# A change to a kernel

A Trainium2 kernel in raw Bass. Each change is traced through the code before it is run; then its result is given, and at the end why.

## The inputs

From the reference program:

~~~python
kernel_name = 'mk_prb_d2_jaxref_r8_49e8df'
~~~

The reference program's inputs, by name, type and shape:

~~~text
L0_attn_x: float32 [16, 256, 128]
L0_attn_Wqkv: float32 [384, 128]
L0_attn_Wout: float32 [128, 128]
L0_ffn_wg: float32 [128, 8]
L0_ffn_W: float32 [8, 128, 128]
L0_ffn_b: float32 [8, 128]
L1_attn_Wqkv: float32 [384, 128]
L1_attn_bqkv: float32 [384]
L1_attn_Wout: float32 [128, 128]
L1_attn_bout: float32 [128]
L1_attn_Wgate: float32 [128, 128]
L1_attn_bgate: float32 [128]
L1_attn_pos_bias: float32 [38, 16]
L1_ffn_gate_w: float32 [128, 8]
L1_ffn_gate_b: float32 [8]
L1_ffn_w1: float32 [8, 128, 512]
L1_ffn_b1: float32 [8, 512]
L1_ffn_w2: float32 [8, 512, 128]
L1_ffn_b2: float32 [8, 128]
L1_ffn_ws1: float32 [128, 512]
L1_ffn_bs1: float32 [512]
L1_ffn_ws2: float32 [512, 128]
L1_ffn_bs2: float32 [128]
~~~

## The kernel

This version passes the check below. Parts that the changes do not touch are left out, as marked.

~~~python
from contextlib import ExitStack
import concourse.bass as bass
from concourse import mybir
F32 = mybir.dt.float32
BF16 = mybir.dt.bfloat16
I32 = mybir.dt.int32
ALU = mybir.AluOpType
ACT = mybir.ActivationFunctionType
AX = mybir.AxisListType
P = 128
B, T, D = 16, 256, 128
H, DK = 16, 8
NT = B * T // P
ST = 4
NS = NT // ST
SC = ST * P
E = 8
CAP = B * T // E
TERMS = 6
PLACES = {"q": ((0, 3, 1), (4, 2, 1), (3, 1, 1)), "k": ((1, 3, 2), (2, 2, 2), (0, 1, 1))}
HROWS = 48
# ... lines 22 to 25 left out
BLK = 64
# ... lines 27 to 34 left out
TOTAL = 2 * B
# ... lines 36 to 40 left out
SLOTS = 2 * P
BLOCKS = 2 * B * T // SLOTS + E
# ... lines 43 to 47 left out
def build(nc, x, wqkv0, wout0, wg0, w_exp0, b_exp0, wqkv1, bqkv1, wout1, bout1, wgate1, bgate1, pos_bias,
# ... lines 49 to 52 left out
    x_slots = nc.dram_tensor("x_slots", (BLOCKS * SLOTS, D), F32, kind="Internal").ap()
    y_slots0 = nc.dram_tensor("y_slots0", (B * T, D), F32, kind="Internal").ap()
    y_slots = nc.dram_tensor("y_slots", (BLOCKS * SLOTS, D), F32, kind="Internal").ap()
    ctx = ExitStack()
    with ctx:
        def sb(name, shape, dt=F32):
            return ctx.enter_context(nc.sbuf_tensor(name, shape, dt))
        def sem(name):
            return ctx.enter_context(nc.semaphore(name))
# ... lines 62 to 86 left out
        at, block_bufs = 2 * TW, {}
# ... lines 88 to 97 left out
        steps16 = sb("steps16", [P, B * T // SLOTS])
# ... lines 99 to 112 left out
        xstat = sb("xstat", [P, SC])
        wraw = xstat[:].rearrange("p (c n) -> p c n", c=4)
# ... lines 115 to 120 left out
        many = spare[:, BLOCKS * E:BLOCKS * E + E * (B * T // SLOTS)].rearrange("p (e n) -> p e n", e=E)
        routes = sb("routes", [P, 3 * NT * E])
        rt = [routes[:, i * NT * E:(i + 1) * NT * E].rearrange("p (t e) -> p t e", e=E) for i in range(3)]
        rt += [xstat[:, i * NT * E:(i + 1) * NT * E].rearrange("p (t e) -> p t e", e=E) for i in range(2)]
# ... lines 125 to 163 left out
        psB = ctx.enter_context(nc.psum_tensor("psB", [P, 512], F32))
        x_first, x_second, x_rest, x_last = sem("x_first"), sem("x_second"), sem("x_rest"), sem("x_last")
        w_in, wt_ps, wt_done, consts = sem("w_in"), sem("wt_ps"), sem("wt_done"), sem("consts")
        stat_done, mom_done, var_done, pow_done = sem("stat_done"), sem("mom_done"), sem("var_done"), sem("pow_done")
        newt, xn_done, xn_turned, xnT_done = sem("newt"), sem("xn_done"), sem("xn_turned"), sem("xnT_done")
        q_ps, k_ps, v_ps = sem("q_ps"), sem("k_ps"), sem("v_ps")
        hi_done, rest_done, mid_done, lo_done = sem("hi_done"), sem("rest_done"), sem("mid_done"), sem("lo_done")
        v_out, logits_out = sem("v_out"), sem("logits_out")
        scratch_in = sem("scratch_in")
        qk_in = [sem(f"qk_in{u}") for u in range(2)]
        scored, exp_done, clipped, weighed = sem("scored"), sem("exp_done"), sem("clipped"), sem("weighed")
        heads_turned, divided_done, ungated_done = sem("heads_turned"), sem("divided_done"), sem("ungated_done")
        rden_done, heads_done, out_ps, x_done = sem("rden_done"), sem("heads_done"), sem("out_ps"), sem("x_done")
        stored = [sem("stored0"), sem("stored1")]
        masks_done, ones_done = sem("masks_done"), sem("ones_done")
        late_in, later_in, wt1_ps, wt1_done = sem("late_in"), sem("later_in"), sem("wt1_ps"), sem("wt1_done")
        lines_done, lines_in = sem("lines_done"), sem("lines_in")
        key_table_in, query_table_in, pos_in = sem("key_table_in"), sem("query_table_in"), sem("pos_in")
# ... lines 182 to 187 stand in the diff
        ranked, maxed, neg_done, negT_ps, negT_done = sem("ranked"), sem("maxed"), sem("neg_done"), sem("negT_ps"), sem("negT_done")
        neg_step, lined, bias_added = sem("neg_step"), sem("lined"), sem("bias_added")
        combined, bias_step = sem("combined"), sem("bias_step")
        ONEHOT_AT, SHIFTED_AT, PLACED_AT, BOTH_AT, SECOND_AT, PLACED1_AT = 6, 7, 16, 38, 39, 46
        WT1 = 5
        LATE, LATER = 11, 16
        biased = sem("biased")
        slots_done, table_done = sem("slots_done"), sem("table_done")
        spare_in, slots_in = sem("spare_in"), sem("slots_in")
        x_in, w2_in, y_stored, picked_in = ([sem(f"{n}{u}") for u in range(2)] for n in ("x_in", "w2_in", "y_stored", "picked_in"))
        xb_turned, xb_done, b1_done, hidb_ps = sem("xb_turned"), sem("xb_done"), sem("b1_done"), sem("hidb_ps")
        gelub_done, yb_ps, yb_done, summed = sem("gelub_done"), sem("yb_ps"), sem("yb_done"), sem("summed")
        first_added = sem("first_added")
        slots0_done, slots0_in, b0_in = sem("slots0_done"), sem("slots0_in"), sem("b0_in")
        x0_in = [sem(f"x0_in{u}") for u in range(2)]
        y0_stored = [sem(f"y0_stored{u}") for u in range(2)]
        x0_turned, x0_done, y0_ps, y0_done = sem("x0_turned"), sem("x0_done"), sem("y0_ps"), sem("y0_done")
        logits_ps, normal_at = sem("logits_ps"), sem("normal_at")
# ... lines 206 to 234 left out
        def _(sp):
# ... lines 236 to 238 left out
            sp.dma_start(wraw[:, 3, :], wout0).then_inc(w_in, 16)
            sp.dma_start(wv0[:, P:P + E], wg0).then_inc(w_in, 16)
            sp.dma_start(X[:, ST:2 * ST, :], x_tiles[:, ST:2 * ST, :]).then_inc(x_second, 16)
            sp.dma_start(X[:, 2 * ST:4 * ST, :], x_tiles[:, 2 * ST:4 * ST, :]).then_inc(x_rest, 16)
            layer = [0]
            def late(dst, src):
                sp.dma_start(dst, src).then_inc(late_in, 16)
            def later(dst, src):
                sp.dma_start(dst, src).then_inc(later_in, 16)
            late(wraw1[:, 0:3, :], wqkv1.rearrange("(c p) d -> p c d", p=P))
            late(wraw1[:, 3, :], wout1)
            late(wraw1[:, 4, :], wgate1)
            for i in range(2):
                late(acc[i][:], w_exp0[4 * i:4 * i + 4].rearrange("e f h -> f e h"))
            late(brow[0:E * HC, :], b1.rearrange("e (c p) -> (e c) p", p=P))
            late(brow[E * HC:E * HC + HC, :], bs1.rearrange("(c p) -> c p", p=P))
            for c in range(2):
                sp.dma_start(brow[E * HC + HC + c:E * HC + HC + c + 1, :].rearrange("c (a d n) -> c a d n", a=2, d=DK),
                             bqkv1[c * P:(c + 1) * P].rearrange("(c n a d) -> c a d n", c=1, n=PAIRS, a=2),
# ... lines 258 to 263 stand in the diff
                    sp.wait_ge(done, 2 * step + n + 1)
                    first, copies, stride = PLACES[w][i]
                    for h2 in range(2):
                        sp.dma_start(bass.AP(tensor=scr.tensor,
                                             offset=scr.offset + (P * (step % 2) + BLK * h2 + DK * first) * PAIRS * SC,
                                             ap=[[SC, BLK], [DK * stride * PAIRS * SC, copies], [1, SC]]),
                                     bass.AP(tensor=parts[w][:].tensor,
                                             offset=parts[w][BLK * h2:BLK * (h2 + 1), i, :].offset,
                                             ap=[[3 * SC, BLK], [0, copies], [1, SC]])).then_inc(scratch_in, 16)
                sp.wait_ge(scratch_in, 192 * (step + 1))
            def load(step):
                if step >= 2:
                    sp.wait_ge(scored, 2 * UNITS * (step - 1))
                else:
                    sp.wait_ge(consts, 5)
                for scr, to in ((scr_q, qs), (scr_k, ks)):
                    for h2 in range(2):
                        rows = slice(BLK * h2, BLK * h2 + HROWS)
                        sp.dma_start(to[step % 2][rows].rearrange("r a t -> r (a t)"), scr[step % 2, rows, :]).then_inc(qk_in[step % 2], 16)
            def load_maxima(m):
                sp.wait_ge(negT_done, m + 1)
                n = m + B
                for h2 in range(2):
                    at = BLK * h2 + HROWS
                    sp.dma_start(qs[n // 2 % 2][at:at + 3, :, n % 2 * T:(n % 2 + 1) * T], mT[:, h2, :]).then_inc(m_in, 16)
            def load_table(to, a, heads_at, done):
                for u, h2 in enumerate(heads_at):
                    sp.dma_start(to[BLK * u:BLK * (u + 1)],
                                 bass.AP(tensor=scr_line.tensor, offset=scr_line.offset + (a * H + h2) * LINE,
                                         ap=[[1, BLK], [2 * LINE, PAIRS], [1, T]])).then_inc(done, 16)
            spread(0)
            load(0)
# ... lines 296 to 305 stand in the diff
            later(bias_g[:], gate_b.rearrange("(a n) -> a n", a=1).to_broadcast([P, E]))
            later(wv1[:, P:P + E], gate_w)
            later(ws1_sb[:], ws1)
            later(ws2_sb[:], ws2.rearrange("(c p) n -> p c n", p=P))
            for t in range(ST):
                later(bdiag1[E * t:E * (t + 1), t, :], b2)
                later(bdiag1[4 * E:4 * E + 1, t, :], bs2.rearrange("(a n) -> a n", a=1))
                later(bdiag1[4 * E + 1:4 * E + 2, t, :], bout1.rearrange("(a n) -> a n", a=1))
# ... lines 314 to 327 stand in the diff
            steps(body)
            layer[0] = 1
            spread(NS)
            load(NS)
            spread(NS + 1)
            load(NS + 1)
            load_maxima(0)
            def body1(s, first, last):
                n = 2 * s
                if s + 2 < 2 * NS:
                    spread(s + 2)
                load_maxima(n + 1 - B)
                if not last:
                    load_maxima(n + 2 - B)
                if s + 2 < 2 * NS:
                    load(s + 2)
                rows = (BLOCKS * SLOTS - B * T) // 2
                if s - NS < 2:
                    fill_slots(B * T + (s - NS) * rows, rows)
            steps(body1, NS)
            def load_block(j, u):
# ... lines 349 to 351 left out
                sp.dma_start(block_bufs["x", u].rearrange("p (a d) -> p a d", a=2),
                             x_slots[bass.ds(j * SLOTS, SLOTS), :].rearrange("(a p) d -> p a d", p=P)).then_inc(x_in[u], 16)
# ... lines 354 to 391 left out
        def _(pool):
# ... lines 393 to 406 left out
            pool.iota(token[:], pattern=[[P, NT]], base=B * T, channel_multiplier=1, allow_small_or_imprecise_dtypes=True)
            pool.iota(steps16[:], pattern=[[SLOTS, B * T // SLOTS]], base=0, channel_multiplier=0,
# ... lines 409 to 415 left out
            def low(step):
                for n, w in enumerate("qk"):
                    pool.wait_ge(rest_done, 2 * step + n + 1)
                    pool.tensor_copy(parts[w][:, 1, :], rest[w][:]).then_inc(mid_done, 1)
                    pool.wait_ge(mid_done, 2 * step + n + 1)
                    pool.tensor_tensor(parts[w][:, 2, :], rest[w][:], parts[w][:, 1, :], ALU.subtract).then_inc(lo_done, 1)
            def constant_rows(u):
                return pool.memset(ks[u][:].rearrange("p a t -> p (a t)").bitcast(F32), TWO_ONES)
            def clear_values(u):
                pool.memset(vals[u][:, :, :, 0:2 * DK], 0.0)
                return pool.memset(vals[u][:, :, :, 2 * DK + 2:VW], 0.0)
            pool.wait_ge(consts, 4)
            power(0)
            pool.wait_ge(normal_at, 1)
            constant_rows(0)
            power(1)
            constant_rows(1).then_inc(consts, 1)
            clear_values(0)
            clear_values(1).then_inc(consts, 1)
            low(0)
            power(2)
            clear_values(2)
            clear_values(3).then_inc(consts, 1)
# ... lines 439 to 445 stand in the diff
            def scatter0(start, end):
                if start == 0:
                    pool.wait_ge(xn_done, NS)
                    pool.wait_ge(slots0_done, 1)
                    pool.wait_ge(spare_in, 32)
                for t in range(start, end):
                    pool.indirect_dma_start(x_slots, bass.IndirectOffsetOnAxis(ap=slots0_at[:, t:t + 1], axis=0),
                                            XN[:, t, :], None).then_inc(slots0_in, 16)
            def load_expert(e):
                u = e % 2
                if e >= 2:
                    pool.wait_ge(x0_turned, e - 1)
                pool.dma_start(x0[u].rearrange("p (a d) -> p a d", d=D),
                               x_slots[e * CAP:(e + 1) * CAP, :].rearrange("(a p) d -> p a d", p=P)).then_inc(x0_in[u], 16)
            def store_expert(e):
                u = e % 2
                pool.wait_ge(y0_done, e + 1)
                pool.dma_start(y_slots0[e * CAP:(e + 1) * CAP, :].rearrange("(a p) d -> p a d", p=P),
                               y0[u].rearrange("p (a d) -> p a d", d=D)).then_inc(y0_stored[u], 16)
            def gather0(at):
                if at == 0:
                    for u in range(2):
                        pool.wait_ge(y0_stored[u], 16 * E // 2)
                if at >= 2:
                    pool.wait_ge(streamed, at - 1)
                for t in range(ST):
                    pool.indirect_dma_start(acc[at % 2][:, t, :], None, y_slots0,
                                            bass.IndirectOffsetOnAxis(ap=slots0_from[:, at * ST + t:at * ST + t + 1], axis=0))\
                        .then_inc(yg_in[at % 2], 16)
            def body(s, first, last):
# ... lines 476 to 495 stand in the diff
            steps(body)
            for e in range(2, E):
                load_expert(e)
                store_expert(e - 2)
            store_expert(E - 2)
            store_expert(E - 1)
            gather0(0)
            gather0(1)
            power(NS)
            gather0(2)
            low(NS)
            power(NS + 1)
            gather0(3)
            low(NS + 1)
            power(NS + 2)
            gather0(4)
            def scatter1(start, end):
                if start == 0:
                    pool.wait_ge(xn_done, 2 * NS)
                    pool.wait_ge(spare_in, 64)
                    pool.wait_ge(slots_done, 1)
                for t in range(start, end):
                    for k in range(2):
                        pool.indirect_dma_start(x_slots, bass.IndirectOffsetOnAxis(ap=slots_at[:, k, t:t + 1], axis=0),
                                                XN[:, t, :], None).then_inc(slots_in, 16)
            def body1(s, first, last):
                at = s - NS
                if s + 2 < 2 * NS:
                    low(s + 2)
# ... lines 525 to 543 left out
        def _(dve):
# ... lines 545 to 547 left out
            def moments_of(step):
# ... lines 549 to 556 left out
                if tiles.stop == (step % NS + 1) * ST:
                    dve.wait_ge(mom_done, (step + 1) * ST)
                    dve.tensor_scalar(var_eps[:, tiles], moments[:, tiles, 1], EPS, None, ALU.add).then_inc(var_done, 1)
            def normalise(step):
# ... lines 561 to 566 left out
                dve.tensor_scalar(newton[:, tiles], newton[:, tiles], -0.5, 1.5, ALU.mult, ALU.add).then_inc(newt, 1)
# ... lines 568 to 574 left out
            def split(step):
                for n, (w, ps) in enumerate((("q", psA), ("k", psB))):
                    dve.wait_ge(hi_done, 2 * step + n + 1)
                    if layer[0]:
                        dve.scalar_tensor_tensor(out=rest[w][:], in0=ps[:], scalar=bqkg[:, n:n + 1], in1=parts[w][:, 0, :],
                                                 op0=ALU.add, op1=ALU.subtract).then_inc(rest_done, 1)
# ... lines 581 to 591 left out
            def finish(u, n):
# ... lines 593 to 603 left out
                if layer[0]:
                    dve.transpose(ungated, turned).then_inc(ungated_done, 1)
                    dve.wait_ge(ungated_done, n + 1 - B)
                    dve.wait_ge(eg_out, n // 2 - NS + 1)
                    dve.wait_ge(out_ps, n)
                    dve.scalar_tensor_tensor(out=heads[:], in0=ungated, scalar=bcol[:, E * HC + HC + 3:E * HC + HC + 4],
                                             in1=eg[n // 2 % 3][:, u * T:(u + 1) * T], op0=ALU.add, op1=ALU.mult).then_inc(heads_done, 1)
# ... lines 611 to 614 left out
            def add_out(n):
                dve.wait_ge(out_ps, n + 1)
                ps = psB if n % 2 else psA
                dst = X[:, 2 * (n % B):2 * (n % B) + 2, :]
                dve.tensor_tensor(dst, dst, ps[:, 0:2 * D].rearrange("p (t d) -> p t d", t=2), ALU.add).then_inc(x_done, 1)
# ... lines 620 to 629 left out
            for u in range(VB):
                for h2 in range(2):
                    rows = slice(BLK * h2, BLK * (h2 + 1))
                    for h in range(2):
                        dve.memset(vals[u][rows, :, :, 2 * DK + h:2 * DK + h + 1], float(h == h2))
            dve.wait_ge(masks_done, 1)
            for h2 in range(2):
                rows = slice(BLK * h2, BLK * (h2 + 1))
                last = dve.tensor_copy(two_ident[rows, :], ident[rows, rows])
# ... lines 639 to 656 left out
            for h2 in range(2):
                rows = slice(BLK * h2, BLK * (h2 + 1))
                for _, at in PAIR_BLOCKS:
                    last = dve.tensor_copy(cap[rows, at:at + BLK], triangle[rows, rows])
            last.then_inc(cap_done, 1)
            dve.wait_ge(cap_done, 2)
            normalise(2)
            split(1)
            count, where = [0], [0, 0]
            def link(instruction):
                count[0] += 1
                instruction.then_inc(routing, 1)
                dve.wait_ge(routing, count[0])
            def wide3(t):
                return spread_over(t, [[NT, P], [1, NT], [0, E]])
            def first_of(onehot, top, logits):
                ranks = spread_over(rank8, [[E, P], [0, NT], [1, E]])
                link(dve.tensor_tensor(onehot, logits, wide3(top), ALU.is_equal))
# ... lines 675 to 682 stand in the diff
                k = 1
                while k < NT:
# ... lines 685 to 693 stand in the diff
                    last = dve.transpose(acc[r][:].rearrange("p t d -> p (t d)"), ps[:])
                last.then_inc(logits_out, 1)
                dve.wait_ge(logits_out, layer[0] + 1)
            def half_logits(r):
                return acc[r][:].rearrange("p t (a e) -> p (t a) e", e=32)[:, :, 0:E]
            def choose0():
                dve.wait_ge(wt1_ps, 4)
                for r in range(2):
                    last = dve.tensor_copy(logit0[:, NT // 2 * r:NT // 2 * (r + 1), :], half_logits(r))
                link(last)
                link(dve.tensor_reduce(out=rs[0][:], in_=logit0[:], axis=AX.X, op=ALU.max))
                first_of(rt[0], rs[0], logit0[:])
                assert count[0] == ONEHOT_AT
                link(dve.tensor_tensor(rt[1], logit0[:], wide3(rs[0]), ALU.subtract))
                assert count[0] == SHIFTED_AT
            def weights0():
                dve.wait_ge(route_exp, 1)
# ... lines 711 to 717 stand in the diff
                link(dve.tensor_scalar(rt[a], rt[b], float(CAP), None, ALU.is_lt))
                link(dve.tensor_tensor(rt[0], rt[a], rt[0], ALU.mult))
                link(dve.tensor_reduce(out=kept[:], in_=rt[0], axis=AX.X, op=ALU.add))
                link(dve.tensor_tensor(rt[b], rt[b], spread_over(slot0_of, [[E, P], [0, NT], [1, E]]), ALU.add))
                link(dve.tensor_tensor(rt[b], rt[b], rt[0], ALU.mult))
                link(dve.tensor_reduce(out=rs[0][:], in_=rt[b], axis=AX.X, op=ALU.add))
                dve.tensor_copy(slots0_from[:], rs[0][:])
                dve.tensor_tensor(gate0[:], kept[:], rs[2][:], ALU.mult)
                link(dve.tensor_scalar(rs[1][:], kept[:], -1.0, 1.0, ALU.mult, ALU.add))
                link(dve.tensor_tensor(rs[1][:], rs[1][:], token[:], ALU.mult))
                link(dve.tensor_tensor(rs[0][:], rs[0][:], rs[1][:], ALU.add))
                dve.tensor_copy(slots0_at[:], rs[0][:]).then_inc(slots0_done, 1)
            def add_bias0(e):
                if e == 0:
                    dve.wait_ge(b0_in, 16)
                u = e % 2
                dve.wait_ge(y0_ps, e + 1)
                if e >= 2:
                    dve.wait_ge(y0_stored[u], 16 * (e // 2))
                dve.tensor_tensor(y0[u].rearrange("p (t d) -> p t d", d=D), psN[e % 4 < 2][:].rearrange("p (t d) -> p t d", d=D),
                                  bass.AP(tensor=b0_all.tensor, offset=b0_all.offset + e * D, ap=[b0_all.ap[0], [0, ST], [1, D]]),
                                  ALU.add).then_inc(y0_done, 1)
            def stream(at):
                dve.wait_ge(yg_in[at % 2], 64 * (at // 2 + 1))
                for t in range(ST):
                    tile = X[:, at * ST + t, :]
                    last = dve.scalar_tensor_tensor(out=tile, in0=acc[at % 2][:, t, :], scalar=gate0[:, at * ST + t:at * ST + t + 1],
                                                    in1=tile, op0=ALU.mult, op1=ALU.add)
                last.then_inc(streamed, 1)
                dve.wait_ge(streamed, at + 1)
            def body(s, first, last):
# ... lines 749 to 802 left out
            add_out(B - 2)
            finish(1, B - 1)
            layer[0] = 1
            def add_bias(n, i):
                dve.wait_ge(scored, UNITS * n + i + 1)
                dve.wait_ge(weighed, weighed_by(n - 1, i))
                if i == 4:
# ... lines 810 to 812 left out
                    last = [dve.tensor_tensor(to[:, h], ps[:, h], table[:, h], ALU.add) for h in range(2)][-1]
                else:
                    to = probs[i].rearrange("p (w c) -> p w c", w=2)
                    for b, at in PAIR_BLOCKS:
                        width = T - BLK * b
                        p0 = pair_of(i, 0)
                        last = dve.tensor_tensor(to[:, :, at:at + width], psS[1][:, :, at:at + width],
                                                 key_table[:, p0:p0 + 3:2, 0:width], ALU.add)
# ... lines 821 to 849 left out
            add_out(B - 1)
# ... lines 851 to 858 left out
            moments_of(NS + 2)
            normalise(NS + 2)
            dve.wait_ge(key_done, 1)
            def choose_first():
                dve.wait_ge(later_in, 16 * LATER)
                for r in range(2):
                    last = dve.tensor_tensor(logit0[:, NT // 2 * r:NT // 2 * (r + 1), :], half_logits(r),
                                             spread_over(bias_g, [[E, P], [0, NT // 2], [1, E]]), ALU.add)
                link(last)
                link(dve.tensor_reduce(out=rs[0][:], in_=logit0[:], axis=AX.X, op=ALU.max))
                first_of(rt[0], rs[0], logit0[:])
            def choose_second():
                link(dve.scalar_tensor_tensor(out=rt[1].rearrange("p t e -> p (t e)"), in0=rt[0].rearrange("p t e -> p (t e)"),
                                              scalar=-1e38, in1=logit0[:].rearrange("p t e -> p (t e)"), op0=ALU.mult, op1=ALU.add))
                link(dve.tensor_reduce(out=rs[1][:], in_=rt[1], axis=AX.X, op=ALU.max))
                first_of(rt[2], rs[1], rt[1])
            def choose_both():
                link(dve.tensor_tensor(rt[1], rt[0], rt[2], ALU.add))
                assert count[0] == BOTH_AT
# ... lines 878 to 884 stand in the diff
                M = B * T // SLOTS
                link(dve.tensor_tensor(many, spread_over(filled, [[E, P], [1, E], [0, M]]),
                                       spread_over(steps16, [[M, P], [0, E], [1, M]]), ALU.is_gt))
                link(dve.tensor_reduce(out=n_blocks[:], in_=many, axis=AX.X, op=ALU.add))
                link(dve.tensor_copy(ends[1][:], n_blocks[:]))
                c, d, k = 1, 0, 1
                while k < E:
                    dve.tensor_copy(ends[d][:, 0:k], ends[c][:, 0:k])
                    link(dve.tensor_tensor(ends[d][:, k:E], ends[c][:, k:E], ends[c][:, 0:E - k], ALU.add))
                    c, d, k = d, c, 2 * k
                assert c == 0
            def slots1():
                link(dve.tensor_tensor(slot0[:], ends[0][:], n_blocks[:], ALU.subtract))
                link(dve.tensor_scalar(slot0[:], slot0[:], float(SLOTS), None, ALU.mult))
                link(dve.tensor_tensor(rt[3], rt[3], spread_over(slot0, [[E, P], [0, NT], [1, E]]), ALU.add))
                for k, (onehot, at) in enumerate(((rt[0], rs[0]), (rt[2], rs[3]))):
                    link(dve.tensor_tensor(rt[4], rt[3], onehot, ALU.mult))
                    link(dve.tensor_reduce(out=at[:], in_=rt[4], axis=AX.X, op=ALU.add))
                    last = dve.tensor_copy(slots_at[:, k, :], at[:])
                last.then_inc(slots_done, 1)
            def blocks():
                link(dve.tensor_tensor(passed, spread_over(numbers, [[BLOCKS, P], [1, BLOCKS], [0, E]]),
                                       spread_over(ends[0], [[E, P], [0, BLOCKS], [1, E]]), ALU.is_ge))
                link(dve.tensor_reduce(out=block_e[:], in_=passed, axis=AX.X, op=ALU.add))
                link(dve.tensor_scalar(block_e[:], block_e[:], float(E - 1), None, ALU.min))
                dve.tensor_copy(block_at[:], block_e[:]).then_inc(table_done, 1)
            def weights1():
                dve.wait_ge(route_exp, 2)
                link(dve.tensor_scalar(rs[0][:], rs[1][:], 1.0, None, ALU.add))
                link(dve.reciprocal(rs[2][:], rs[0][:]))
                link(dve.tensor_tensor(rs[1][:], rs[1][:], rs[2][:], ALU.mult))
                link(dve.tensor_tensor(rt[0], rt[0], wide3(rs[2]), ALU.mult))
                link(dve.tensor_tensor(rt[2], rt[2], wide3(rs[1]), ALU.mult))
                dve.tensor_tensor(comb[:, 0:NT, :], rt[0], rt[2], ALU.add).then_inc(comb_done, 1)
            def body1(s, first, last):
                n = 2 * s
                at = s - NS
                for u in range(2):
                    ranks = not (last and u)
                    m = n + u + 1 - B
# ... lines 925 to 936 left out
                    if not (first and u == 0):
# ... lines 938 to 954 left out
                    if not (first and u == 0):
# ... lines 956 to 973 left out
            def shared(s):
                stream = X[:, bass.ds(s * ST, ST), :]
                dve.wait_ge(bias_ps, s + 1)
                dve.tensor_tensor(stream, psA[:].rearrange("p (t d) -> p t d", t=ST), stream, ALU.add).then_inc(bias_added, 1)
# ... lines 978 to 980 left out
                dve.tensor_tensor(stream, psN[0][:].rearrange("p (t d) -> p t d", t=ST), stream, ALU.add).then_inc(y_used, 1)
            def take_tokens(j, u):
                dve.wait_ge(xb_turned, j + 1)
                dve.tensor_copy(block_bufs["xT", u], (psB if u else psA)[:, 0:SLOTS]).then_inc(xb_done, 1)
# ... lines 985 to 1014 left out
            def combine(s, pair, u):
# ... lines 1016 to 1018 left out
                for k in range(2):
                    for t in range(ST):
# ... lines 1021 to 1024 left out
                        done = dve.scalar_tensor_tensor(out=acc[u][:, t, :],
                                                        in0=picked[:, bass.ds(s * ST + t, 1), k, :].rearrange("p a d -> p (a d)"),
                                                        scalar=rs[2 - k][:, bass.ds(s * ST + t, 1)], in1=before,
                                                        op0=ALU.mult, op1=ALU.add)
# ... lines 1029 to 1044 left out
        def _(act):
            act.wait_ge(wt_ps, 1)
            for c in range(2):
                act.activation(wT0[:, c, :].rearrange("p (a d n) -> p n a d", a=2, d=DK),
                               psA[:, c * P:(c + 1) * P].rearrange("p (n a d) -> p n a d", n=PAIRS, a=2), ACT.Copy)
            act.activation(wT0[:, 2:4, :].rearrange("p c d -> p (c d)"), psA[:, 2 * P:4 * P], ACT.Copy).then_inc(wt_done, 1)
            act.wait_ge(wt_done, 1)
            act.wait_ge(w_in, 48)
            act.activation(wv0[:, 0:P].rearrange("p (a n d) -> p a n d", a=2, n=PAIRS),
                           wT0[:, 2, :].rearrange("p (n a d) -> p a n d", a=2, n=PAIRS), ACT.Copy).then_inc(wt_done, 1)
            def turn(step):
                act.wait_ge(xn_turned, step + 1)
                act.activation(normal_T(step), psA[:], ACT.Copy).then_inc(xnT_done, 1)
# ... lines 1058 to 1064 left out
            def project(step, first):
                if not first:
# ... lines 1067 to 1070 left out
                else:
                    act.activation(parts["q"][:, 0, :], psA[:], ACT.Copy).then_inc(hi_done, 1)
                act.wait_ge(k_ps, step + 1)
                if layer[0]:
                    act.activation(parts["k"][:, 0, :], psB[:], ACT.Identity, bias=bqkg[:, 1:2]).then_inc(hi_done, 1)
                else:
                    act.activation(parts["k"][:, 0, :], psB[:], ACT.Copy).then_inc(hi_done, 1)
            def values_out(step):
                for u, ps in enumerate((psB, psA) if layer[0] else (psA, psB)):
# ... lines 1080 to 1085 left out
                    for h2 in range(2):
                        rows = slice(BLK * h2, BLK * (h2 + 1))
                        at = vals[n % VB][rows, :, :, DK * h2:DK * (h2 + 1)]
                        last = act.activation(at, ps[rows, 0:T].rearrange("p (b a d) -> p b a d", b=NB, d=DK), ACT.Copy)
                    last.then_inc(v_out, 1)
            def take_expert(e):
# ... lines 1092 to 1094 left out
                act.activation(x0T[e % 2], (psA if e % 4 < 2 else psB)[:], ACT.Copy).then_inc(x0_done, 1)
# ... lines 1096 to 1109 left out
            act.activation(w0T[:, 0:4, :].rearrange("p c d -> p (c d)"), psA[:], ACT.Copy).then_inc(wt1_done, 1)
            act.wait_ge(wt1_ps, 2)
            act.activation(w0T[:, 4:8, :].rearrange("p c d -> p (c d)"), psB[:], ACT.Copy).then_inc(wt1_done, 1)
            normalise(2)
            act.wait_ge(wt1_ps, 3)
            for c in range(2):
                act.activation(wT1[:, c, :].rearrange("p (a d n) -> p n a d", a=2, d=DK),
                               psA[:, c * P:(c + 1) * P].rearrange("p (n a d) -> p n a d", n=PAIRS, a=2), ACT.Copy,
                               scale=1.0 if c else SCALE)
            act.activation(wT1[:, 2, :], psA[:, 2 * P:3 * P], ACT.Copy)
            act.activation(wT1[:, 3, :], psA[:, 3 * P:4 * P], ACT.Copy, scale=0.5).then_inc(wt1_done, 1)
            act.activation(wv1[:, 0:P].rearrange("p (a n d) -> p a n d", a=2, n=PAIRS),
                           psA[:, 2 * P:3 * P].rearrange("p (n a d) -> p a n d", a=2, n=PAIRS), ACT.Copy).then_inc(wt1_done, 1)
            act.wait_ge(wt1_ps, 4)
            act.activation(wT1[:, 4, :], psB[:, 0:P], ACT.Copy)
            nb = E * HC + HC
            act.activation(bcol[:], psB[:, P:P + nb + 4], ACT.Copy)
            act.activation(bqkg[:, 0:1], psB[:, P + nb:P + nb + 1], ACT.Copy, scale=SCALE)
            act.activation(bqkg[:, 1:2], psB[:, P + nb + 1:P + nb + 2], ACT.Copy)
            act.activation(bqkg[:, 2:3], psB[:, P + nb + 2:P + nb + 3], ACT.Copy, scale=0.5).then_inc(wt1_done, 1)
            project(1, False)
            turn(2)
            def copy_key_table():
                act.wait_ge(key_table_in, 32)
                act.activation(key_table, backward(turned_key), ACT.Copy).then_inc(key_done, 1)
            def raise_query_table(h2):
                act.wait_ge(key_done, 1)
                act.wait_ge(query_table_in, 32 * (h2 + 1))
                act.activation(query_parts[:, h2], backward(turned_query), ACT.Copy).then_inc(query_high, 1)
            def body(s, first, last):
                n = 2 * s
                e = AT_ONCE * (s - FIRST_EXPERTS)
                exps(n, 0)
                if s == 0:
                    normalise(3)
                if s == 1:
                    normalise(6)
                if s == 2:
                    act.wait_ge(routing, SHIFTED_AT)
                    act.activation(rt[1], rt[1], ACT.Exp).then_inc(route_exp, 1)
# ... lines 1150 to 1155 stand in the diff
                exps(n, 2)
                if s == 1:
                    turn(6)
                if s == 2:
                    raise_query_table(1)
                if 0 <= e < E:
                    take_expert(e)
                exps(n, 3)
                if s == 1:
                    turn(7)
                if s + 2 < NS:
                    project(s + 2, False)
                exps(n, 4)
                if s == 1:
                    copy_key_table()
                if 0 <= e < E:
                    take_expert(e + 1)
                exps(n + 1, 0)
                exps(n + 1, 1)
# ... lines 1175 to 1192 left out
            def combT_out(n):
# ... lines 1194 to 1196 left out
                act.activation(combT[0:4 * E, :], psA[0:4 * E, 0:P], ACT.Copy).then_inc(combT_done, 1)
# ... lines 1198 to 1204 left out
            def maxima_out(m):
# ... lines 1206 to 1208 left out
                ps = psB if m % 2 == 0 else psA
                act.activation(mT[:].rearrange("r h (b i) -> r h b i", b=NB),
                               ps[0:3 * PAIRS, :].rearrange("r (b h i) -> r h b i", b=NB, h=2), ACT.Copy).then_inc(negT_done, 1)
            def exps1(n, i):
                act.wait_ge(biased, UNITS * (n - B) + i + 1)
# ... lines 1214 to 1224 left out
            def body1(s, first, last):
# ... lines 1226 to 1241 left out
                if at == 4:
                    act.wait_ge(routing, SECOND_AT)
                    act.activation(rs[1][:], rs[1][:], ACT.Exp).then_inc(route_exp, 1)
                maxima_out(n + 1 - B)
# ... lines 1246 to 1252 left out
                if not last:
                    maxima_out(n + 2 - B)
# ... lines 1255 to 1282 left out
        def _(pe):
# ... lines 1284 to 1293 left out
            def project(step):
# ... lines 1295 to 1297 left out
                pe.matmul(psB[:], w[:, 1, :], normal_T(step), start=True, stop=True).then_inc(k_ps, 1)
# ... lines 1299 to 1305 left out
            def logits(wv):
                for r, ps in enumerate((psA, psB)):
# ... lines 1308 to 1313 left out
            def values(step):
                for u, ps in ((0, psA), (1, psB)):
# ... lines 1316 to 1321 left out
            def score_unit(n, i, ps, rows, done):
# ... lines 1323 to 1330 left out
                for w, p, b, at in cells:
                    width = T - BLK * b
                    for h2 in range(2):
                        r = BLK * h2
                        last = pe.matmul(ps[r:r + BLK, w, at:at + width], kb[r:r + rows, p, t0 + BLK * b:t0 + BLK * (b + 1)],
                                         qb[r:r + rows, p, t0 + BLK * b:t0 + T], start=(w not in begun), stop=True, skip_group_check=True)
                    begun.add(w)
# ... lines 1338 to 1369 left out
            def out_project(u, n):
                pe.wait_ge(heads_done, n + 1)
                ps = psB if u else psA
# ... lines 1373 to 1389 left out
            for e in range(4):
                last = pe.transpose(psB[:, e * P:(e + 1) * P], acc[1][:, e, :], ident[:])
# ... lines 1392 to 1397 left out
            pe.transpose(psB[:, 0:P], wraw1[:, 4, :], ident[:])
            nb = E * HC + HC + 4
            pe.transpose(psB[:, P:P + nb], brow, ident[0:nb, 0:nb]).then_inc(wt1_ps, 1)
# ... lines 1401 to 1406 left out
            def count_tokens(chosen):
                flat = chosen.rearrange("p t e -> p (t e)")
                pe.matmul(psB[:, 0:NT * E], upper[:], flat, start=True, stop=True)
                pe.matmul(psB[:, NT * E:2 * NT * E], ones_sq[:], flat, start=True, stop=True).then_inc(loc_ps, 1)
            def turn_expert(e):
                ps = psA if e % 4 < 2 else psB
# ... lines 1413 to 1423 left out
            def body(s, first, last):
# ... lines 1425 to 1430 left out
                if s == 2:
                    pe.wait_ge(routing, ONEHOT_AT)
                    count_tokens(rt[0])
# ... lines 1434 to 1446 left out
                values_read(n + 2)
                if n:
                    pe.wait_ge(x_done, n - 1)
                if s == 1:
                    pe.wait_ge(xnT_done, 6)
                    turn(6)
                if experts:
                    turn_expert(e)
                score(n, 3)
                if s == 1:
                    pe.wait_ge(xnT_done, 7)
                    turn(7)
                if e > 0:
                    pe.wait_ge(y0_done, e)
                weigh(n, 0)
                if s + 2 < NS:
                    if s == 0:
                        pe.wait_ge(xnT_done, 4)
# ... lines 1465 to 1471 stand in the diff
                score(n, 4)
                if n:
                    pe.wait_ge(rest_done, 2 * min(s + 2, NS - 1) + 2)
                    out_project(1, n - 1)
                if experts:
                    pe.wait_ge(heads_done, n)
                    expert(e)
                    pe.wait_ge(rest_done, 2 * min(s + 2, NS - 1) + 1)
                    turn_expert(e + 1)
                score(n + 1, 0)
                weigh(n, 1)
                score(n + 1, 1)
                if experts:
                    pe.wait_ge(y0_done, e + 1)
                    expert(e + 1)
                weigh(n, 2)
                score(n + 1, 2)
                if not last:
                    if experts:
# ... lines 1491 to 1516 left out
            weigh(B - 1, 1)
            weigh(B - 1, 2)
            layer[0] = 1
            def score1(n, i):
                c = UNITS * n + i
                if i == 0:
                    pe.wait_ge(m_in, 32 * (n - B + 1))
                if c == UNITS * B:
                    pe.wait_ge(exp_done, c)
                else:
                    pe.wait_ge(biased, c - UNITS * B)
                score_unit(n, i, psS[1], HROWS + 3, scored)
            def rank(m, i):
                n = m + B
                if i == 0:
                    pe.wait_ge(qk_in[n // 2 % 2], 64 * (n // 4 + 1))
                if m == 0 and i == 0:
                    pe.wait_ge(exp_done, UNITS * B)
# ... lines 1535 to 1561 left out
            def turn_maxima(m):
                pe.wait_ge(neg_done, m + 1)
                n = m + B
                if m:
                    pe.wait_ge(negT_done, m)
                ps = psB if m % 2 == 0 else psA
# ... lines 1568 to 1581 left out
            def values1(step):
                for u, ps in ((0, psB), (1, psA)):
# ... lines 1584 to 1590 left out
            pe.wait_ge(x_done, B - 1)
# ... lines 1592 to 1598 left out
            out_project(1, B - 1)
            layer[0] = 1
            pe.wait_ge(x_done, B)
            values1(NS)
            values_read(B + 2)
# ... lines 1604 to 1609 left out
            def body1(s, first, last):
                n = 2 * s
                m = n - B
                rank(m + 1, 0)
                at = s - NS
                if not first:
# ... lines 1616 to 1627 left out
                if not first:
# ... lines 1629 to 1642 left out
                if not first:
# ... lines 1644 to 1667 left out
                if at == 4:
                    pe.wait_ge(x_done, n)
                    pe.wait_ge(routing, BOTH_AT)
                    count_tokens(rt[1])
# ... lines 1672 to 1684 left out
                if at == 4:
                    pe.wait_ge(routing, PLACED1_AT)
# ... lines 1687 to 1709 left out
            def turn_block(j, u, pair):
                pe.wait_ge(x_in[u], 32 * (pair + 1))
                ps = psB if u else psA
# ... lines 1713 to 1758 left out
def kernel(**inputs):
# ... lines 1760 to 1768 left out
    args.append(nc.dram_tensor("out_x", (B, T, D), F32, kind="ExternalOutput").ap())
# ... lines 1770 to 1772 left out
~~~

## The check

Each version is built for the chip and then run in the instruction-level simulator with its race detector on. The run must end, and the outputs must be finite and agree with the reference within bounds. A version can fail by a data race, a semaphore race, a deadlock, NaN or inf, wrong values, a read of memory that it has not written, or a refusal by the build. The simulator fills memory that was never written with NaN and refuses most reads of bytes that still belong to an earlier tile.

## Change 1, to the kernel above

~~~diff
--- before.py
+++ after.py
@@ -182,6 +182,7 @@
         key_done, query_high, query_low = sem("key_done"), sem("query_high"), sem("query_low")
         cap_done, m_in = sem("cap_done"), sem("m_in")
         routing, loc_ps, route_exp, comb_done = sem("routing"), sem("loc_ps"), sem("route_exp"), sem("comb_done")
+        counts_out = sem("counts_out")
         comb_s_done, combT_ps, combT_done = sem("comb_s_done"), sem("combT_ps"), sem("combT_done")
         bias_ps = sem("bias_ps")
         gate_ps, gate_read, eg_out = sem("gate_ps"), sem("gate_read"), sem("eg_out")
@@ -258,6 +259,11 @@
                              allow_slow_non_contiguous=True).then_inc(late_in, 16)
             late(brow[E * HC + HC + 2:E * HC + HC + 3, :], bgate1.rearrange("(c p) -> c p", p=P))
             late(brow[E * HC + HC + 3:E * HC + HC + 4, :], bqkv1[2 * P:3 * P].rearrange("(c p) -> c p", p=P))
+            x_rows = x.rearrange("b t d -> (b t) d")
+            def fill_slots(first, rows):
+                sp.dma_start(x_slots[first:first + rows, :].rearrange("(p a) d -> p (a d)", p=P),
+                             x_rows[0:rows, :].rearrange("(p a) d -> p (a d)", p=P)).then_inc(spare_in, 16)
+            fill_slots(0, B * T // 2)
             def spread(step):
                 for n, i in ((0, 0), (1, 0), (0, 1), (0, 2), (1, 1), (1, 2)):
                     w, scr, done = "qk"[n], (scr_q, scr_k)[n], (hi_done, mid_done, lo_done)[i]
@@ -296,10 +302,6 @@
             sp.dma_start(X[:, 4 * ST:NT, :], x_tiles[:, 4 * ST:NT, :]).then_inc(x_last, 16)
             spread(1)
             load(1)
-            x_rows = x.rearrange("b t d -> (b t) d")
-            def fill_slots(first, rows):
-                sp.dma_start(x_slots[first:first + rows, :].rearrange("(p a) d -> p (a d)", p=P),
-                             x_rows[0:rows, :].rearrange("(p a) d -> p (a d)", p=P)).then_inc(spare_in, 16)
             sp.wait_ge(lines_done, 1)
             sp.dma_start(scr_line.rearrange("a h c -> h a c"), lines).then_inc(lines_in, 16)
             sp.dma_start(b0_all, b_exp0.rearrange("(a e) d -> a (e d)", a=1).to_broadcast([P, E * D])).then_inc(b0_in, 16)
@@ -314,14 +316,13 @@
             def body(s, first, last):
                 if s + 2 < NS:
                     spread(s + 2)
+                if s + 2 < NS:
+                    load(s + 2)
                 if s == 0:
                     sp.wait_ge(lines_in, 16)
                     load_table(turned_key, 0, (0, 1), key_table_in)
                     load_table(turned_query, 1, (0, 0), query_table_in)
-                if s + 2 < NS:
-                    load(s + 2)
-                if s < 2:
-                    fill_slots(s * B * T // 2, B * T // 2)
+                    fill_slots(B * T // 2, B * T // 2)
                 if s == 1:
                     sp.wait_ge(query_low, 1)
                     load_table(turned_query, 1, (1, 1), query_table_in)
@@ -439,7 +440,7 @@
             low(1)
             def lower_query_table(h2):
                 pool.wait_ge(query_high, h2 + 1)
-                pool.wait_ge(lo_done, 2 * h2 + 8)
+                pool.wait_ge(lo_done, 6 * h2 + 8)
                 low_half = query_parts[BLK:P, h2]
                 pool.tensor_tensor(low_half, backward(turned_query[BLK:P]), low_half, ALU.subtract).then_inc(query_low, 1)
                 pool.wait_ge(query_low, h2 + 1)
@@ -476,20 +477,22 @@
                 if s == 0:
                     low(2)
                     power(4)
-                elif s + 2 < NS and s not in (3, 4):
+                elif s + 2 < NS and s not in (2, 3, 4):
                     low(s + 2)
                 if s == 1:
                     lower_query_table(0)
                 if s == 2:
+                    scatter0(0, 8)
+                    low(s + 2)
+                    scatter0(8, 14)
+                if s == 3:
+                    scatter0(14, 18)
+                    low(s + 2)
+                    scatter0(18, 28)
+                if s == 4:
+                    scatter0(28, NT)
+                    low(s + 2)
                     lower_query_table(1)
-                    scatter0(0, 8)
-                if s == 3:
-                    scatter0(8, 12)
-                    low(s + 2)
-                    scatter0(12, 24)
-                if s == 4:
-                    low(s + 2)
-                    scatter0(24, NT)
                     pool.wait_ge(slots0_in, 16 * NT)
                     load_expert(0)
                     load_expert(1)
@@ -675,8 +678,8 @@
                 link(dve.tensor_tensor(onehot, onehot, ranks, ALU.mult))
                 link(dve.tensor_reduce(out=rs[3][:], in_=onehot, axis=AX.X, op=ALU.max))
                 link(dve.tensor_tensor(onehot, onehot, wide3(rs[3]), ALU.is_equal))
-            def places(a, b, n_loc):
-                dve.wait_ge(loc_ps, n_loc)
+            def places(a, b, counted):
+                totals = counted[:, NT * E:2 * NT * E].rearrange("p (t e) -> p t e", e=E)
                 dve.memset(rt[a][:, 0, :], 0.0)
                 dve.tensor_copy(totals_last[:], totals[:, NT - 1, :])
                 link(dve.tensor_copy(rt[a][:, 1:NT, :], totals[:, 0:NT - 1, :]))
@@ -685,9 +688,8 @@
                     dve.tensor_copy(rt[b][:, 0:k, :], rt[a][:, 0:k, :])
                     link(dve.tensor_tensor(rt[b][:, k:NT, :], rt[a][:, k:NT, :], rt[a][:, 0:NT - k, :], ALU.add))
                     a, b, k = b, a, 2 * k
-                link(dve.tensor_tensor(rt[b], psB[:, 0:NT * E].rearrange("p (t e) -> p t e", e=E), rt[a], ALU.add))
+                link(dve.tensor_tensor(rt[b], counted[:, 0:NT * E].rearrange("p (t e) -> p t e", e=E), rt[a], ALU.add))
                 return a, b
-            totals = psB[:, NT * E:2 * NT * E].rearrange("p (t e) -> p t e", e=E)
             def turn_logits():
                 dve.wait_ge(logits_ps, layer[0] + 1)
                 for r, ps in enumerate((psA, psB)):
@@ -711,7 +713,8 @@
                 link(dve.tensor_reduce(out=rs[1][:], in_=rt[1], axis=AX.X, op=ALU.add))
                 link(dve.reciprocal(rs[2][:], rs[1][:]))
             def places0():
-                where[:] = places(1, 2, 1)
+                dve.wait_ge(counts_out, 1)
+                where[:] = places(1, 2, xstat[:])
                 assert count[0] == PLACED_AT
             def slots0():
                 a, b = where
@@ -878,7 +881,8 @@
                 link(dve.tensor_tensor(rs[1][:], rs[1][:], rs[0][:], ALU.subtract))
                 assert count[0] == SECOND_AT
             def places1():
-                scan = places(3, 4, 2)
+                dve.wait_ge(loc_ps, 2)
+                scan = places(3, 4, psB[:])
                 assert count[0] == PLACED1_AT and scan == (4, 3)
             def slots_of_experts():
                 link(dve.tensor_tensor(filled[:], rt[4][:, NT - 1, :], totals_last[:], ALU.add))
@@ -1150,6 +1154,9 @@
                 exps(n, 1)
                 if s == 0:
                     turn(3)
+                if s == 2:
+                    act.wait_ge(loc_ps, 1)
+                    act.activation(xstat[:], psB[:], ACT.Copy).then_inc(counts_out, 1)
                 if s == 1:
                     normalise(7)
                     turn(5)
@@ -1465,7 +1472,7 @@
                     if s == 1:
                         pe.wait_ge(xnT_done, 8)
                     if s == 2:
-                        pe.wait_ge(routing, PLACED_AT)
+                        pe.wait_ge(counts_out, 1)
                     if experts:
                         pe.wait_ge(x0_done, e + 1)
                     project(s + 2)
~~~

### Trace

1. Hunks in diff order:
 - (a) A new semaphore `counts_out`.
 - (b, c) SP: `x_rows` and `fill_slots` move ahead of `spread`, and `fill_slots(0, B * T // 2)` is issued there. It touches DRAM `x_slots` and `spare_in`.
 - (d) SP body: `load(s + 2)` goes ahead of the table loads, and the second fill sits under `s == 0`.
 - (e) Pool: the `lo_done` wait in `lower_query_table` becomes `6 * h2 + 8`.
 - (f) Pool body: `low(4)`, the scatter0 pieces and `lower_query_table(1)` are reordered over s = 2, 3, 4.
 - (g, h) DVE `places` takes `counted`; the shared `totals` name is removed.
 - (i) `places0` waits on `counts_out` and reads `xstat`.
 - (j) `places1` waits on `loc_ps` 2 and reads `psB`.
 - (k) ACT at s = 2 copies `psB` to `xstat`.
 - (l) PE at s = 2 waits on `counts_out` 1 instead of `routing` PLACED_AT before `project(4)`.

2. Fills. B*T = 4096, so the first fill covers rows 0..2047 and the second rows 2048..4095, as before. Each row group is 16 rows per partition, and 128 partitions times 16 gives 2048. `scatter0` waits for `spare_in` 32, which is both DMAs at full count. Could one partial DMA meet that wait? The two fills contribute exactly 32 in total, and the fills of body1 sit later on SP. Could body1's fills start early enough to lend increments? SP reaches them only after `spread(NS)`, whose `hi_done` wait is 17. The Trainium skill warns that a shared count can be met by a later DMA's partial increments; here no third fill is in flight, since layer 1's first projection follows layer 0's `scatter0`. `scatter1` waits for 64, the total of four. The source `x` is only read. Closed.

3. Names. `fill_slots` is defined in the SP function before its first call and is still visible to `body` and `body1`. `x_slots` and `x` exist earlier in `build`. After the removal of `totals`, `places` defines it from `counted`; both `totals[:, NT - 1, :]` and `totals[:, 0:NT - 1, :]` lie in `places`. `xstat[:]` is [128, 512] F32, and NT*E = 256, so 256:512 fits. Closed.

4. SP at s = 0. `load(2)` waits for `scored` >= 2*UNITS, the scores of n = 0 and 1. Does any of those need the key table? ACT asks for `key_table_in` 32 first in `copy_key_table`, at s = 1 after `exps(n, 4)`. The scores of n = 0, 1 belong to PE's s = 0 and use steps already loaded. So SP passes and then issues the tables. At s = 1 the order stays `load(3)`, then the wait on `query_low` 1. No cycle here.

5. The `lo_done` count. `low(step)` brings it to 2*(step+1). For h2 = 0 at s = 1, after `low(3)`, it is 8, and the wait is 8. For h2 = 1 at s = 4, after `low(6)`, it is 14, and 6 + 8 = 14. The former 2*1+8 = 10 matched `low(4)`. The wait still covers exactly the Pool work before it. Closed.

6. Pool body coverage. s = 0 runs low(2), s = 1 low(3), s = 2 low(4), s = 3 low(5), s = 4 low(6), s = 5 low(7). The condition `s not in (2, 3, 4)` stops a second low(4). Scatter ranges are 0–8, 8–14, 14–18, 18–28, 28–32: all 32 tiles once. The wait for `slots0_in` 16*32 follows all of them, with `load_expert(0)` after. Good.

7. Can `low(4)` behind `slots0_done` make a cycle? `low(4)` now needs DVE's `slots0`. `low(4)` feeds `spread(4)` and `load(4)`, wanted by the scores at s = 4, and it frees `parts` and `rest` for step 5. So `slots0` must stand in DVE's order before anything that depends on `project(5)` or `split(5)`. The former code put `scatter0(0, 8)` at the end of s = 2 ahead of `low(5)`, which proves only that `slots0` does not depend on `low(5)`. The DVE body is left out, so the exact place is not printed. `places0` had to finish before `project(4)` in the former code, since PE waited on PLACED_AT there, so DVE is in the routing chain before `split(4)`; no printed line puts `slots0` after `split(5)`. This stays a residual risk, with no failure shown.

8. ACT's copy. At s = 2 PE waits for `routing` ONEHOT_AT, then `count_tokens(rt[0])` writes all 512 columns of `psB` and increments `loc_ps`. ACT, after `exps(n, 1)`, waits for `loc_ps` 1, copies and increments `counts_out`. Does PE need ACT beyond `exps(n, 1)` to reach the counting? ACT has already waited for SHIFTED_AT = 7, later than ONEHOT_AT = 6. The counting stands near the top of the PE body, ahead of `score(n, 3)`; lines 1425 to 1430 before it are left out. Nothing printed closes a cycle.

9. `psB` after the copy. `project(4)` writes `psB` after `counts_out` 1, which the ACT instruction itself raises on completion. DVE no longer reads `psB` for the counts, so dropping PLACED_AT leaves no reader behind. Within the printed PE lines between counting and projecting, only `turn_expert` could use `psB`, and it needs `experts`; the experts' data is loaded at s = 4. Lines 1434 to 1446 are left out, but they stood under the same need before: `psB` had to hold the counts until PLACED_AT. Reading one PSUM source on ACT and writing SBUF F32 is legal.

10. `rt[0]` as a PE operand. DVE overwrites `rt[0]` in `slots0`, after its wait on `counts_out`, which follows `loc_ps`, which follows the matmuls. Ordered. `rt[1]`, overwritten by `places(1, 2, ...)`, was exponentiated by ACT and consumed in `weights0` behind `route_exp`. Ordered.

11. `xstat` as a destination. Its printed aliases are `wraw` (setup weights) and `rt[3]`, `rt[4]`. `wraw` is loaded under `w_in` and turned by PE before `wt_ps`; ACT waits for `wt_ps` and `w_in` at its start. `rt[3]`, `rt[4]` are used in layer 1 (`places(3, 4, ...)`) by DVE, the same engine that reads `xstat` in `places0`, with many links between. Other users, such as in moments, may stand in left-out lines; all layer-0 normalisations are issued by s = 1 on ACT (`normalise(7)`), before this copy. No conflict is printed.

12. `places0` counts. The links in `places` are unchanged: one copy, the scan steps for k = 1, 2, 4, 8, 16, and one add, which is 7. PLACED_AT and PLACED1_AT hold. `rt[b]` and the counts in `xstat` are distinct for (1, 2). For `places1`, `rt[3]` and `rt[4]` lie in `xstat` but the counts come from `psB`, so the scan does not destroy them, and PE's wait on PLACED1_AT still guards `psB`. Values are whole numbers copied in fp32, hence exact.

13. The delayed `lower_query_table(1)`. It reads `turned_query` and rewrites `query_parts` at s = 4. The last writer of `turned_query` is the SP load under `query_low` 1, and ACT's `raise_query_table(1)` at s = 2 gives `query_high` 2. No printed line waits for `query_low` 2 or rewrites these in layer 0; the expert loads come after it on Pool.

14. Weighing. No fault is shown. The riskiest new access is ACT's write of `xstat` from `psB`, closed by `act.wait_ge(loc_ps, 1)` before it and by `counts_out` for both DVE and PE after it. The remaining doubts are the unseen place of `slots0` and unseen users of `xstat`. The forecast is a pass.

Verdict before the run: it passes the check (chance of passing: 80 in 100).

### Result

The version failed with a data race.

~~~text
RaceCondition: Serialization hazard (Pool instruction with Q7 core 4 reading SBUF partitions 64-79 then Pool instruction with Q7 core 0 reading SBUF partitions 64-79): the earlier instruction completes at semaphore $202 >= 512 and engine Pool has only waited for $202 >= 0 when the current instruction issues; two Q7 cores both reading, or both writing, the same 16 SBUF partitions at the same time can corrupt data and hang the Pool engine (seen on trn2 hardware). Make the Pool engine wait for the earlier instruction's completion before it issues the current one.
Earlier instruction:
I-1003 :  PL DMACopy out=[dt.float32@x_slots_set:[[128, 10240], [1, 128]]] in=[dt.float32@XN_set+3968:[[4096, 128], [1, 128]], dt.int32@slots0_at_set+31:[[32, 128], [1, 1]], R[Pool_last_index_1001]] queue=qPoolDynamic mode=Copy oob_is_err=True cce_op=AluOpType.bypass single_packet=False ant_dge_precooked=False  update:S[slots0_in]+=16
Current instruction:
I-1014 :  PL TensorTensor wait:S[lo_done]>=14 out=[dt.bfloat16@tables_set+1054720:[[16384, 64], [1, 2048]]] in=[dt.float32@tables_set+528639:[[8192, 64], [256, 8], [-1, 256]], dt.bfloat16@tables_set+1054720:[[16384, 64], [1, 2048]]] op=AluOpType.subtract  update:S[query_low]++1
~~~

## Trying a fix

The earlier instruction is the last `scatter0` DMA, for t = 31 (`slots0_at_set+31`). It updates `slots0_in`, whose full count is 16 * 32 = 512, and Pool has waited only for 0. The current one, with `lo_done` >= 14, is the subtract of `lower_query_table(1)`. Its operands start at partition 64, so Q7 core 0 takes partitions 64-79, which core 4 reads for the DMA. Before the change this call preceded every scatter; moving it behind `scatter0(28, NT)` but ahead of `pool.wait_ge(slots0_in, 16 * NT)` exposed the clash. `lo_done` 14 proves `low(6)` complete, not the DMAs. The repair must put that existing wait before the subtract. This keeps the new early scatters. `lower_query_table(0)` runs before any scatter, and `low` works on operands from partition 0, so neither needs the cure.

~~~diff
--- before.py
+++ after.py
@@ -493,6 +493,6 @@
                     scatter0(28, NT)
                     low(s + 2)
+                    pool.wait_ge(slots0_in, 16 * NT)
                     lower_query_table(1)
-                    pool.wait_ge(slots0_in, 16 * NT)
                     load_expert(0)
                     load_expert(1)
~~~

The wait for 512 now covers all 32 scatter DMAs before core 0 touches partitions 64-79, and the `query_low` wait inside the helper finishes the subtract before `load_expert(0)` issues. No count changes and `low(6)` stays ahead, so a new cycle is unlikely. The scatters depend on nothing from the subtract. What remains is a fault that the first one hid, in the unseen uses of `xstat` or the unseen place of `slots0`. Chance of passing: 85 in 100.

The patched version passed the check.

The run confirms that Pool's full-count wait ahead of the subtract removes the reported overlap, and that no further fault shows in the check; the patched version was not run on a chip. The patch cures the fault by ordering alone. It gives up the overlap of `lower_query_table(1)` with the last scatters, and keeps the rest of the change. The try's "must" is too strong: the order before the change, with this call ahead of every scatter, also kept the two apart.

## Why change 1 failed

The rule comes from the message: two Q7 cores must not both read, or both write, the same 16 SBUF partitions at the same time, so Pool must wait for the earlier instruction's completion before it issues the later one.

Before the change, the `query_low` wait that closes `lower_query_table(1)` separated its subtract from `scatter0(0, 8)`, the first scatter. The hazard is real on trn2, though whether this pair would meet in time was not run.

The trace in hindsight. Step 13 went wrong. It asked who writes `turned_query` and who waits for `query_low`, and closed with "the expert loads come after it on Pool". Its claim that "No printed line waits for `query_low` 2" is also false: `pool.wait_ge(query_low, h2 + 1)` inside `lower_query_table` waits for 2 when `h2` is 1. It never asked which Pool work was still unfinished before the moved call.

Step 5 had said that "The wait still covers exactly the Pool work before it"; that holds for the `low` calls but not for the scatters, since the scatters raise `slots0_in`, not `lo_done`. Step 6 listed the pieces and placed the `slots0_in` wait after them without setting `lower_query_table(1)` between the two.

The printed code showed it: `low_half = query_parts[BLK:P, h2]` starts at partition 64, the index operand `slots0_at[:, t:t + 1]` spans all partitions, and the first `slots0_in` wait stands below the call.

Step 14 therefore ranked ACT's `xstat` write as the riskiest access. The doubt of step 7, `low(4)` behind `slots0_done`, is still present in the patched version, which keeps `low(s + 2)` after `scatter0(0, 8)`, and no deadlock arose there.

To carry over. When a Pool compute instruction whose operands start at a partition other than 0 is moved behind indirect DMAs issued from Pool, check that Pool has waited for those DMAs' own semaphore at full count; a wait on other Pool compute does not cover them.
